# A change to a kernel

A Trainium2 kernel in Tile for eight cores. Each change is traced through the code before it is run; then its result is given, and at the end why.

## The inputs

From the reference program:

~~~python
kernel_name = 'mk_prb_d1_jaxref_r4_57c1df'
_drawn_inputs = setup_float32
def setup_float32(seed: int=0):
    np.random.seed(seed)
    _w = jnp.asarray
    def _L0_attn_setup():
        import jax, jax.numpy as jnp
        import numpy as np
        HEADS = 16
        DIM_HEAD = 64
        B, T, C = (4, 512, 256)
        def apply_rope(x):
            d = x.shape[-1]
            seq_len = x.shape[1]
            inv_freq = 1.0 / 10000.0 ** (jnp.arange(0, d, 2, dtype=jnp.float32) / d)
            pos = jnp.arange(seq_len, dtype=jnp.float32)
            ang = pos[:, None] * inv_freq[None, :]
            sin = jnp.sin(ang)[None]
            cos = jnp.cos(ang)[None]
            x1, x2 = (x[..., 0::2], x[..., 1::2])
            rot = jnp.stack([x1 * cos - x2 * sin, x1 * sin + x2 * cos], axis=-1)
            return rot.reshape(x.shape)
        key = jax.random.key(0)
        ks = jax.random.split(key, 6)
        inner = HEADS * DIM_HEAD
        w = 0.02
        return {'x': jax.random.normal(ks[0], (B, T, C), dtype=jnp.float32), 'Wq': jax.random.normal(ks[1], (C, inner), dtype=jnp.float32) * w, 'Wk': jax.random.normal(ks[2], (C, inner), dtype=jnp.float32) * w, 'Wv': jax.random.normal(ks[3], (C, inner), dtype=jnp.float32) * w, 'Wo': jax.random.normal(ks[4], (inner, C), dtype=jnp.float32) * w, 'bo': jnp.zeros((C,), dtype=jnp.float32)}
    _L0_attn_in = _L0_attn_setup()
    def _L0_ffn_setup():
        import jax, jax.numpy as jnp
        import numpy as np
        B, S, D, E, H, K = (64, 512, 256, 32, 1024, 8)
        key = jax.random.key(0)
        k0, k1, k2, k3 = jax.random.split(key, 4)
        x = jax.random.normal(k0, (B, S, D), jnp.float32)
        gate_w = jax.random.normal(k1, (E, D), jnp.float32) * (1.0 / np.sqrt(D))
        gate_b = jnp.zeros((E,), jnp.float32)
        w1 = jax.random.normal(k2, (E, D + 1, H), jnp.float32) * (1.0 / np.sqrt(D + 1))
        w2 = jax.random.normal(k3, (E, H + 1, D), jnp.float32) * (1.0 / np.sqrt(H + 1))
        return {'x': x, 'gate_w': gate_w, 'gate_b': gate_b, 'w1': w1, 'w2': w2}
    _L0_ffn_in = _L0_ffn_setup()
    _d = {'L0_attn_x': _L0_attn_in['x'], 'L0_attn_Wq': _L0_attn_in['Wq'], 'L0_attn_Wk': _L0_attn_in['Wk'], 'L0_attn_Wv': _L0_attn_in['Wv'], 'L0_attn_Wo': _L0_attn_in['Wo'], 'L0_attn_bo': _L0_attn_in['bo'], 'L0_ffn_gate_w': _L0_ffn_in['gate_w'], 'L0_ffn_gate_b': _L0_ffn_in['gate_b'], 'L0_ffn_w1': _L0_ffn_in['w1'], 'L0_ffn_w2': _L0_ffn_in['w2']}
    _x0 = _d['L0_attn_x']
    _d['L0_attn_x'] = jax.random.normal(jax.random.fold_in(jax.random.key(0), 1), (4, 1024, 256), dtype=_x0.dtype)
    del _x0
    return _d
def setup_float32(seed=0):
    import zlib
    import numpy as np
    out = dict(_drawn_inputs(seed))
    spreads = {'L0_attn_bo': (0.0, 0.1), 'L0_ffn_gate_b': (0.0, 0.1)}
    factors = {'L0_attn_Wq': 8.0, 'L0_attn_Wk': 8.0, 'L0_attn_Wv': 3.311, 'L0_attn_Wo': 3.303}
    for name, (base, spread) in spreads.items():
        noise = np.random.default_rng([zlib.crc32(name.encode()), seed]).standard_normal(out[name].shape)
        drawn = base * np.exp(spread * noise) if base else spread * noise
        out[name] = jnp.asarray(drawn.astype(out[name].dtype))
    for name, factor in factors.items():
        out[name] = (out[name] * factor).astype(out[name].dtype)
    return out
def setup_inputs():
    return {k: jnp.asarray(v).astype(jnp.bfloat16) for k, v in setup_float32(0).items()}
~~~

## The kernel

This version passes the check below.

~~~python
from contextlib import ExitStack
import numpy as np
import concourse.bass as bass
import concourse.tile as tile
from concourse import mybir
from concourse.libnrt import get_dma_mask_from_physical, PhysicalAddress
from concourse.replica_groups import logical_to_physical_core_id
BF = mybir.dt.bfloat16
F32 = mybir.dt.float32
ALU = mybir.AluOpType
ACTF = mybir.ActivationFunctionType
def input_shard_spec():
    return {
        "L0_attn_x": (("core_a", "core_b"), None, None),
        "L0_attn_Wq": (None, "hbm"),
        "L0_attn_Wk": (None, "hbm"),
        "L0_attn_Wv": (None, "hbm"),
        "L0_attn_Wo": ("hbm", None),
        "L0_ffn_gate_w": ("hbm", None),
        "L0_ffn_gate_b": ("hbm",),
        "L0_ffn_w1": (("hbm", "core_a", "core_b"), None, None),
        "L0_ffn_w2": (("hbm", "core_a", "core_b"), None, None),
    }
def _bf16(a):
    import ml_dtypes
    return np.ascontiguousarray(a.astype(ml_dtypes.bfloat16))
def _tables():
    d = np.arange(128) % 64
    inv = 1.0 / 10000.0 ** ((2.0 * (d // 2)) / 64.0)
    ang = inv.astype(np.float32)[:, None] * np.arange(1024, dtype=np.float32)[None, :]
    sign = np.where(d % 2 == 0, -1.0, 1.0)[:, None]
    return _bf16(np.stack([np.cos(ang), np.sin(ang) * sign], axis=1))
def kernel(tc, ins, outs):
    nc = tc.nc
    x_d = ins["L0_attn_x"]
    out_d = outs[0]
    T, C, HD = 1024, 256, 512
    NT = 8
    E = mybir.EngineType
    tab_d = nc.inline_tensor(_tables(), name="ropetab")
    id_d = nc.inline_tensor(_bf16(np.eye(128)), name="identm")
    es = ExitStack()
    with es:
        cpool = es.enter_context(tc.tile_pool(name="const", bufs=1))
        wpool = es.enter_context(tc.tile_pool(name="work", bufs=2))
        ptpool = es.enter_context(tc.tile_pool(name="pt", bufs=3))
        ps2 = es.enter_context(tc.tile_pool(name="ps2", bufs=3, space=bass.MemoryType.PSUM))
        ps1 = es.enter_context(tc.tile_pool(name="ps1", bufs=2, space=bass.MemoryType.PSUM))
        es.enter_context(tc.manual_schedule())
        def S2():
            return ps2.tile([128, 2, 512], F32, tag="s", name="s")
        def S1():
            return ps1.tile([128, 512], F32, tag="m", name="m")
        def S1b():
            return ps1.tile([128, 1024], BF, tag="m", name="mb")
        x_sb = cpool.tile([128, NT, C], BF, name="x_sb")
        x_v = x_d[:, :, :].rearrange("o (t p) c -> p (o t) c", p=128)
        ident = cpool.tile([128, 128], BF, name="ident")
        wq = cpool.tile([128, 2, HD], BF, name="wq")
        wk = cpool.tile([128, 2, HD], BF, name="wk")
        wv = cpool.tile([128, 2, HD], BF, name="wv")
        wqs = cpool.tile([128, 2, HD], BF, name="wqs")
        wks = cpool.tile([128, 2, HD], BF, name="wks")
        tab = cpool.tile([128, 2, T], BF, name="tab")
        gw = cpool.tile([16, C], BF, name="gw")
        gb = cpool.tile([16, 1], BF, name="gb")
        gbf = cpool.tile([16, 1], F32, name="gbf")
        wo = cpool.tile([128, 4, C], BF, name="wo")
        w1 = cpool.tile([128, 4, 2, 1024], BF, name="w1")
        w1b = cpool.tile([4, 1024], BF, name="w1b")
        w2 = cpool.tile([128, 4, 8, C], BF, name="w2")
        w2b = cpool.tile([4, C], BF, name="w2b")
        stats = cpool.tile([128, NT, 6], F32, name="stats")
        mv = cpool.tile([128, NT, 2], F32, name="mv")
        rstd = cpool.tile([128, NT], F32, name="rstd")
        nmr = cpool.tile([128, NT], F32, name="nmr")
        veps = cpool.tile([128, NT], F32, name="veps")
        mhalf = cpool.tile([128, 2], F32, name="mhalf")
        xn = cpool.tile([128, NT, C], BF, name="xn")
        xnT = cpool.tile([128, 2, T], BF, name="xnT")
        qz = cpool.tile([128, 2, 4, T], BF, name="qz")
        kt = cpool.tile([128, 4, T], BF, name="kt")
        v_sb = cpool.tile([128, NT, 8, 65], BF, name="v_sb")
        o_sb = cpool.tile([128, NT, HD], BF, name="o_sb")
        rec = cpool.tile([128, 4, 4, 4], F32, name="rec")
        mT = cpool.tile([128, T], BF, name="mT")
        oT = cpool.tile([128, C], BF, name="oT")
        m_tok = cpool.tile([128, NT, 16], BF, name="m_tok")
        snd1 = cpool.tile([128, 8, 8], BF, name="snd1")
        rcv1 = cpool.tile([128, 8, 8], BF, name="rcv1")
        snd2 = cpool.tile([128, 8, 8], BF, name="snd2")
        rcv2 = cpool.tile([128, 8, 8], BF, name="rcv2")
        gwT = cpool.tile([128, 2, 16], BF, name="gwT")
        ex = cpool.tile([16, T], F32, name="ex")
        rp = cpool.tile([16, T], F32, name="rp")
        lg = cpool.tile([16, T], F32, name="lg")
        mx = cpool.tile([16, 8], F32, name="mx")
        mxe = cpool.tile([16, 8], F32, name="mxe")
        nmx = cpool.tile([16, 1], F32, name="nmx")
        sm = cpool.tile([16, 1], F32, name="sm")
        rs = cpool.tile([16, 1], F32, name="rs")
        drs = cpool.tile([16, 16], BF, name="drs")
        mt = cpool.tile([128, 2, 4, 4], BF, name="mt")
        hT = cpool.tile([128, 128], BF, name="hT")
        orv = cpool.tile([128, 2, 4, 4], BF, name="orv")
        part = cpool.tile([128, NT, C], BF, name="part")
        half_in = cpool.tile([128, 4, C], BF, name="half_in")
        red = cpool.tile([128, 4, C], BF, name="red")
        fin = cpool.tile([128, 4, 8, C], BF, name="fin")
        half = cpool.tile([128, 128], BF, name="half")
        oneh = ident[0:4, 0:4].unsqueeze(2).to_broadcast([4, 4, 4])
        o_v = out_d[:, :, :].rearrange("b (t p) c -> p b t c", p=128)
        def ldw(w, n):
            return dict(out=w[:], in_=ins["L0_attn_" + n][:, :].rearrange("(c p) n -> p c n", p=128))
        def ld_tab(a, b, eng):
            eng.dma_start(out=tab[:, :, a:b], in_=tab_d[:, :, a:b])
        def ld_w1(e, c):
            nc.sync.dma_start(out=w1[:, e, c], in_=ins["L0_ffn_w1"][e, c * 128:(c + 1) * 128, :])
        def ld_w2(e, h):
            nc.sync.dma_start(out=w2[:, e, 4 * h:4 * h + 4], in_=ins["L0_ffn_w2"][e, 512 * h:512 * h + 512, :].rearrange("(k p) o -> p k o", p=128))
        def zero(eng, a, b):
            for h in range(2):
                eng.memset(qz[64 - 64 * h:128 - 64 * h, h, :, a:b], 0.0)
        def ln_a(k):
            sl = slice(2 * k, 2 * k + 2)
            for t in (2 * k, 2 * k + 1):
                nc.vector.bn_stats(out=stats[:, t, :], in_=x_sb[:, t, :])
            for t in (2 * k, 2 * k + 1):
                nc.vector.bn_aggr(out=mv[:, t, :], in_=stats[:, t, :])
            nc.vector.tensor_scalar(out=veps[:, sl], in0=mv[:, sl, 1], scalar1=1e-5, scalar2=None, op0=ALU.add)
            nc.gpsimd.tensor_tensor(out=rstd[:, sl], in0=veps[:, sl], in1=mhalf[:], op=ALU.pow)
        def ln_b(k, act=False, eng=None):
            sl = slice(2 * k, 2 * k + 2)
            nc.vector.scalar_tensor_tensor(out=nmr[:, sl], in0=mv[:, sl, 0], scalar=-1.0, in1=rstd[:, sl], op0=ALU.mult, op1=ALU.mult)
            for t in (2 * k, 2 * k + 1):
                if act and t % 2 == 1:
                    nc.scalar.activation(out=xn[:, t, :], in_=x_sb[:, t, :], func=ACTF.Identity, scale=rstd[:, t:t + 1], bias=nmr[:, t:t + 1])
                else:
                    (eng or nc.vector).tensor_scalar(out=xn[:, t, :], in0=x_sb[:, t, :], scalar1=rstd[:, t:t + 1], scalar2=nmr[:, t:t + 1], op0=ALU.mult, op1=ALU.add)
        def tr(k, act=False):
            tk = slice(256 * k, 256 * k + 256)
            tp = S1b()
            for c in range(2):
                for i2 in range(2):
                    o = (c * 2 + i2) * 128
                    nc.tensor.transpose(out=tp[:, o:o + 128], in_=xn[:, 2 * k + i2, c * 128:(c + 1) * 128], identity=ident[:])
            src = tp[:, 0:512].rearrange("p (c t) -> p c t", c=2)
            if act:
                nc.scalar.copy(out=xnT[:, :, tk], in_=src)
            else:
                nc.vector.tensor_copy(out=xnT[:, :, tk], in_=src)
        st = {}
        def pj_m(k, qi, p0=0, p1=4):
            tk = slice(256 * k, 256 * k + 256)
            w = (wq, wk)[qi]
            if p0 == 0:
                st["ps", k, qi] = S2()[:].rearrange("p a (b t) -> p (a b) t", b=2)
            pv = st["ps", k, qi]
            for p in range(p0, p1):
                for c in range(2):
                    nc.tensor.matmul(pv[:, p, :], w[:, c, p * 128:(p + 1) * 128], xnT[:, c, tk], start=(c == 0), stop=(c == 1))
        def pj_e(k, qi, p0=0, p1=4):
            if p0 == 0:
                for n in ("xt", "xr", "t1", "t2"):
                    st[n, k, qi] = wpool.tile([128, 4, 256], BF, tag=n, name=n, bufs=3 if n in ("xt", "xr") else 2)
            xt, xr = st["xt", k, qi][:, p0:p1], st["xr", k, qi][:, p0:p1]
            nc.scalar.copy(out=xt, in_=st["ps", k, qi][:, p0:p1])
            nc.sync.dma_start(out=xr[0::2], in_=xt[1::2])
            (nc.gpsimd if k < 1 else nc.sync).dma_start(out=xr[1::2], in_=xt[0::2])
        def rp_1(k, qi, p0=0, p1=4):
            tk = slice(256 * k, 256 * k + 256)
            nc.vector.tensor_tensor(out=st["t1", k, qi][:, p0:p1], in0=st["xt", k, qi][:, p0:p1], in1=tab[:, 0, tk].unsqueeze(1).to_broadcast([128, p1 - p0, 256]), op=ALU.mult)
        def rp_2(k, qi, p0=0, p1=4):
            tk = slice(256 * k, 256 * k + 256)
            t1, t2 = st["t1", k, qi][:, p0:p1], st["t2", k, qi][:, p0:p1]
            nc.vector.tensor_tensor(out=t2, in0=st["xr", k, qi][:, p0:p1], in1=tab[:, 1, tk].unsqueeze(1).to_broadcast([128, p1 - p0, 256]), op=ALU.mult)
            if qi == 1:
                nc.vector.tensor_tensor(out=kt[:, p0:p1, tk], in0=t1, in1=t2, op=ALU.add)
            else:
                for h in range(2):
                    r = slice(64 * h, 64 * h + 64)
                    nc.vector.tensor_tensor(out=qz[r, h, p0:p1, tk], in0=t1[r], in1=t2[r], op=ALU.add)
        def swp(qi, eng):
            for o in range(2):
                w, ws = (wq, wk)[qi], (wqs, wks)[qi]
                (eng.copy if eng is nc.scalar else eng.tensor_copy)(out=ws[:, :, o::2], in_=w[:, :, 1 - o::2])
        def pj0_m(qi, p0):
            pv = S2()[:].rearrange("p a (b t) -> p (a b) t", b=2)
            st["ps0", qi, p0] = pv
            for s in range(2):
                for p in range(2):
                    for c in range(2):
                        w = ((wq, wk), (wqs, wks))[s][qi]
                        nc.tensor.matmul(pv[:, 2 * s + p, :], w[:, c, (p0 + p) * 128:(p0 + p + 1) * 128], xnT[:, c, 0:256], start=(c == 0), stop=(c == 1))
        def pj0_e(qi, p0):
            st["xt0", qi, p0] = wpool.tile([128, 4, 256], BF, tag="xt", name="xt0", bufs=3)
            nc.scalar.copy(out=st["xt0", qi, p0], in_=st["ps0", qi, p0])
        def rp0(qi, p0):
            x0 = st["xt0", qi, p0][:].rearrange("p (s a) t -> p s a t", s=2)
            tt = wpool.tile([128, 2, 2, 256], BF, tag="t1", name="tt", bufs=2)
            nc.vector.tensor_tensor(out=tt[:], in0=x0, in1=tab[:, :, 0:256].unsqueeze(2).to_broadcast([128, 2, 2, 256]), op=ALU.mult)
            if qi == 1:
                nc.vector.tensor_tensor(out=kt[:, p0:p0 + 2, 0:256], in0=tt[:, 0], in1=tt[:, 1], op=ALU.add)
            else:
                for h in range(2):
                    r = slice(64 * h, 64 * h + 64)
                    nc.vector.tensor_tensor(out=qz[r, h, p0:p0 + 2, 0:256], in0=tt[r, 0], in1=tt[r, 1], op=ALU.add)
        def pv_m(k):
            ps = S2()
            for i2 in range(2):
                t = 2 * k + i2
                for c in range(2):
                    nc.tensor.matmul(ps[:, i2, :], xnT[:, c, t * 128:(t + 1) * 128], wv[:, c, :], start=(c == 0), stop=(c == 1))
            st["pv", k] = ps
        def pv_e(k):
            nc.scalar.copy(out=v_sb[:, 2 * k:2 * k + 2, :, 0:64], in_=st["pv", k][:].rearrange("p i (h d) -> p i h d", h=8))
        units = [(k, p, u) for k in range(4) for p in range(4) for u in [k] + list(range(k))]
        def s_mm(k, p, u):
            ps = S2()
            for jj in range(2):
                j = 2 * u + jj
                q0 = 256 * k + (128 if j == 2 * k + 1 else 0)
                N = 256 * (k + 1) - q0
                nc.tensor.matmul(
                    ps[:, jj, 0:2 * N].rearrange("p (i h q) -> p i h q", h=2, q=128),
                    kt[:, p, j * 128:(j + 1) * 128],
                    qz[:, :, p, q0:q0 + N].rearrange("p h (i q) -> p i h q", q=128), start=True, stop=True)
            st["s", k, p, u] = ps
        def s_exp(k, p, u):
            if u == k:
                st["pt", k, p] = ptpool.tile([128, 4096], BF, tag="pt", name="pt")
            pt = st["pt", k, p]
            W = 1024 if u < k else 768
            nc.scalar.activation(out=pt[:, 1024 * u:1024 * u + W], in_=st["s", k, p, u][:].rearrange("p a b -> p (a b)")[:, 0:W], func=ACTF.Exp, scale=0.125)
            if u == k:
                dv = pt[:, 1024 * k:1024 * k + 1024].rearrange("p (j b x) -> p j b x", j=2, x=128)[:, :, 0:2, :]
                nc.gpsimd.affine_select(out=dv, in_=dv, pattern=[[0, 2], [0, 2], [1, 128]], compare_op=ALU.is_ge, fill=0.0, base=0, channel_multiplier=-1)
        def blk(pt, k, j, i2, h):
            o = j * 512 + (256 if (i2 == 1 and j <= 2 * k) else 0) + h * 128
            return pt[:, o:o + 128]
        def av(k, p):
            pt = st["pt", k, p]
            ps = S1()
            pv = ps[:, 0:260].rearrange("p (n d) -> p n d", n=4)
            for i2 in range(2):
                i = 2 * k + i2
                for h in range(2):
                    for j in range(i + 1):
                        nc.tensor.matmul(pv[:, i2 * 2 + h, :], blk(pt, k, j, i2, h), v_sb[:, j, 2 * p + h, :], start=(j == 0), stop=(j == i))
            return lambda: av_norm(k, p, pv)
        def av_norm(k, p, pv):
            nc.vector.reciprocal(out=rec[:, p, k, :].unsqueeze(2), in_=pv[:, :, 64:65])
            nc.vector.tensor_tensor(
                out=o_sb[:, 2 * k:2 * k + 2, 128 * p:128 * p + 128].rearrange("p i (h d) -> p i h d", h=2),
                in0=pv[:, :, 0:64].rearrange("p (i h) d -> p i h d", i=2),
                in1=rec[:, p, k, :].rearrange("p (i h) -> p i h", i=2).unsqueeze(3).to_broadcast([128, 2, 2, 64]),
                op=ALU.mult)
        def av_part(k, p, u, first, last):
            pt = st["pt", k, p]
            if first:
                st["avp"] = S1()
            pv = st["avp"][:, 0:260].rearrange("p (n d) -> p n d", n=4)
            for i2 in range(2):
                i = 2 * k + i2
                for h in range(2):
                    js = [j for j in (2 * u, 2 * u + 1) if j <= i]
                    for j in js:
                        nc.tensor.matmul(pv[:, i2 * 2 + h, :], blk(pt, k, j, i2, h), v_sb[:, j, 2 * p + h, :], start=(first and i2 == 0 and h == 0 and j == js[0]), stop=(last and j == js[-1]), skip_group_check=True)
            if last:
                av_norm(k, p, pv)
        def rt_gw():
            tp = S1b()
            for c in range(2):
                nc.tensor.transpose(out=tp[:, c * 16:(c + 1) * 16], in_=gw[:, c * 128:(c + 1) * 128], identity=ident[0:16, 0:16])
            nc.vector.tensor_copy(out=gwT[:].rearrange("p c e -> p (c e)"), in_=tp[:, 0:32])
            nc.vector.tensor_copy(out=gbf[:], in_=gb[:])
        def rt_log():
            ps = S2()
            for n in range(2):
                for c in range(2):
                    nc.tensor.matmul(ps[0:16, n, :], gwT[:, c, :], xnT[:, c, n * 512:(n + 1) * 512], start=(c == 0), stop=(c == 1))
            st["lg"] = ps
        def rt_lge():
            nc.scalar.activation(out=lg[:].rearrange("p (a b) -> p a b", a=2), in_=st["lg"][0:16, :, :], func=ACTF.Identity, bias=gbf[:])
        def rt_max():
            nc.vector.max(out=mx[:], in_=lg[:])
            nc.vector.tensor_scalar(out=nmx[:], in0=mx[:, 0:1], scalar1=-1.0, scalar2=None, op0=ALU.mult)
        def rt_exp():
            nc.scalar.activation(out=ex[:], in_=lg[:], func=ACTF.Exp, bias=nmx[:], accum_out=sm[:])
            nc.scalar.activation(out=mxe[:], in_=mx[:], func=ACTF.Exp, bias=nmx[:])
        def rt_sel():
            nc.vector.match_replace(out=rp[:], in_to_replace=mxe[:], in_values=ex[:], imm_value=0.0)
            nc.vector.reciprocal(out=rs[:], in_=sm[:])
            nc.vector.tensor_scalar(out=drs[:], in0=ident[0:16, 0:16], scalar1=rs[:], scalar2=None, op0=ALU.mult)
        def rt_sub():
            nc.vector.tensor_tensor(out=mT[0:16, :], in0=ex[:], in1=rp[:], op=ALU.subtract)
        def rt_tok():
            ps = S1()
            for t in range(NT):
                nc.tensor.matmul(ps[:, t * 16:(t + 1) * 16], mT[0:16, t * 128:(t + 1) * 128], drs[:], start=True, stop=True)
            nc.vector.tensor_copy(out=m_tok[:].rearrange("p t e -> p (t e)"), in_=ps[:, 0:128])
        def rt_mrg():
            ps = S1()
            for c in range(2):
                for t in range(NT):
                    nc.tensor.matmul(ps[:, c * 16:(c + 1) * 16], xn[:, t, c * 128:(c + 1) * 128], m_tok[:, t, :], start=(t == 0), stop=(t == NT - 1))
            for hh in range(2):
                nc.vector.tensor_copy(
                    out=snd1[:].rearrange("p (b s) (c e) -> p b s c e", s=2, c=2)[:, :, hh],
                    in_=ps[:, 0:32].rearrange("p (c b e) -> p b c e", c=2, b=4))
        def ffn_in():
            nc.vector.tensor_copy(
                out=mt[:].rearrange("p c e b -> p b c e").unsqueeze(2),
                in_=rcv1[:].rearrange("p (b s) (c e) -> p b s c e", s=2, c=2)[:, :, bass.ds(hh_v, 1)])
        def ffn_1(e):
            if e == 0:
                st["h"] = S2()
            ps = st["h"][:, 0, :]
            if e == 0:
                for k in range(8):
                    nc.tensor.matmul(ps[:, k * 16:(k + 1) * 16], w1b[:, k * 128:(k + 1) * 128], oneh, start=(k == 0), stop=False, skip_group_check=True)
            for k in range(8):
                o = (k * 4 + e) * 4
                for c in range(2):
                    nc.tensor.matmul(ps[:, o:o + 4], w1[:, e, c, k * 128:(k + 1) * 128], mt[:, c, e, :], start=False, stop=(c == 1), skip_group_check=True)
        def ffn_g():
            nc.scalar.activation(out=hT[:], in_=st["h"][:, 0, 0:128], func=ACTF.Gelu)
        def ffn_2():
            ps = S1()
            for c in range(2):
                nc.tensor.matmul(ps[:, c * 16:(c + 1) * 16], w2b[:, c * 128:(c + 1) * 128], oneh, start=(c == 0), stop=False, skip_group_check=True)
            for c in range(2):
                for e in range(4):
                    o = (c * 4 + e) * 4
                    for k in range(8):
                        nc.tensor.matmul(ps[:, o:o + 4], w2[:, e, k, c * 128:(c + 1) * 128], hT[:, (k * 4 + e) * 4:(k * 4 + e) * 4 + 4], start=False, stop=(k == 7), skip_group_check=True)
            for hh in range(2):
                nc.vector.tensor_copy(
                    out=snd2[:].rearrange("p (b s) (c e) -> p b s c e", s=2, c=2)[:, :, hh],
                    in_=ps[:, 0:32].rearrange("p (c e b) -> p b c e", c=2, e=4))
        def ffn_back():
            nc.vector.tensor_copy(
                out=orv[:].rearrange("p c b e -> p b c e").unsqueeze(2),
                in_=rcv2[:].rearrange("p (b s) (c e) -> p b s c e", s=2, c=2)[:, :, bass.ds(hh_v, 1)])
            tp = S1b()
            for c in range(2):
                nc.tensor.transpose(out=tp[0:16, c * 128:(c + 1) * 128], in_=orv[:, c].rearrange("p b e -> p (b e)"), identity=ident[:])
            nc.vector.tensor_scalar(out=oT[0:16, :], in0=tp[0:16, 0:256], scalar1=rs[:], scalar2=None, op0=ALU.mult)
        def ft(i):
            tp = S1b()
            for p in range(4):
                nc.tensor.transpose(out=tp[:, p * 128:(p + 1) * 128], in_=o_sb[:, i, p * 128:(p + 1) * 128], identity=ident[:])
            ot = wpool.tile([128, 4, 128], BF, tag="ot", name="ot", bufs=6)
            nc.vector.tensor_copy(out=ot[:].rearrange("p k q -> p (k q)"), in_=tp[:, 0:512])
            st["ot", i] = ot
        def psum_out(i, pv, ps_, first, last):
            if first:
                nc.tensor.matmul(pv, mT[:, i * 128:(i + 1) * 128], oT[:], start=True, stop=False, skip_group_check=True)
            for n, (w_, p) in enumerate(ps_):
                nc.tensor.matmul(pv, w_, wo[:, p, :], start=False, stop=(last and n == len(ps_) - 1), skip_group_check=True)
        def fw(i):
            pv = S1()[:, 0:C]
            psum_out(i, pv, [(st["ot", i][:, p, :], p) for p in range(4)], True, True)
            nc.vector.scalar_tensor_tensor(out=part[:, i, :], in0=x_sb[:, i, :], scalar=0.5, in1=pv, op0=ALU.mult, op1=ALU.add)
        def last_t(p0, p1):
            tp = S1b()
            w = (p1 - p0) * 128
            for i2 in range(2):
                for p in range(p0, p1):
                    o = i2 * w + (p - p0) * 128
                    nc.tensor.transpose(out=tp[:, o:o + 128], in_=o_sb[:, 6 + i2, p * 128:(p + 1) * 128], identity=ident[:])
            ot = wpool.tile([128, 2, p1 - p0, 128], BF, tag="otl%d" % p0, name="otl", bufs=1)
            nc.vector.tensor_copy(out=ot[:].rearrange("p i k q -> p (i k q)"), in_=tp[:, 0:2 * w])
            st["otl", p0] = ot
        def last_x():
            st["acc"] = S2()
            for i2 in range(2):
                nc.tensor.matmul(st["acc"][:, i2, 0:C], half[:], x_sb[:, 6 + i2, :], start=True, stop=False, skip_group_check=True)
                nc.tensor.matmul(st["acc"][:, i2, 0:C], mT[:, (6 + i2) * 128:(7 + i2) * 128], oT[:], start=False, stop=False, skip_group_check=True)
        def last_w(p0, p1):
            for i2 in range(2):
                psum_out(6 + i2, st["acc"][:, i2, 0:C], [(st["otl", p0][:, i2, p - p0, :], p) for p in range(p0, p1)], False, False)
        def last_end():
            tp = S1b()
            ot = wpool.tile([128, 2, 128], BF, tag="ote", name="ote", bufs=1)
            for i2 in range(2):
                nc.tensor.transpose(out=tp[:, i2 * 128:(i2 + 1) * 128], in_=o_sb[:, 6 + i2, 384:512], identity=ident[:])
            nc.vector.tensor_copy(out=ot[:].rearrange("p i q -> p (i q)"), in_=tp[:, 0:256])
            for i2 in range(2):
                psum_out(6 + i2, st["acc"][:, i2, 0:C], [(ot[:, i2, :], 3)], False, True)
            for i2 in range(2):
                (nc.vector.tensor_copy if i2 else nc.scalar.copy)(out=part[:, 6 + i2, :], in_=st["acc"][:, i2, 0:C])
        with tc.collective(replica_groups=[list(range(8))], shared_outs=[rcv1[:], rcv2[:], half_in[:], fin[:]], sems=10) as cc:
            sems = cc.sems
            def a2a_1():
                cc.remote_dma_broadcast_einops(rcv1[:], snd1[:], remote_sem=sems[0], rearrange="R p S f -> S p R f")
                cc.wait_inc(sems[0], 16, acquire=[rcv1[:]])
            def a2a_2():
                cc.remote_dma_broadcast_einops(rcv2[:], snd2[:], remote_sem=sems[1], rearrange="R p S f -> S p R f")
                cc.wait_inc(sems[1], 16, acquire=[rcv2[:]])
            def core(arm, r):
                return logical_to_physical_core_id(arm.logical - arm.logical % 8 + r, arm.node_id_4)
            def p2p(arm, out, in_, r, sem):
                dst = core(arm, r)
                pa = PhysicalAddress.from_phys(dst, node_id=arm.node_id_4)
                cc.remote_dma(out, in_, remote_sem=sem, pid=pa.pnc, routing_id=pa.rid, dma_engine_mask=get_dma_mask_from_physical(arm.pa.phys, dst))
            def arrivals(arm, srcs, r):
                return sum(get_dma_mask_from_physical(core(arm, q), core(arm, r)).bit_count() for q in srcs)
            def send(k):
                for arm in tc.SwitchCoreId([E.Pool], n=256):
                    me = arm.logical % 8
                    p2p(arm, half_in[:, k], part[:, 2 * k + 1 - me % 2], me ^ 1, sems[2 + k])
                    cc.wait_inc(sems[2 + k], arrivals(arm, [me ^ 1], me), acquire=[half_in[:, k]])
            def add(k):
                nc.vector.tensor_tensor(out=red[:, k].unsqueeze(1), in0=part[:, 2 * k:2 * k + 2][:, bass.ds(hh_v, 1)], in1=half_in[:, k].unsqueeze(1), op=ALU.add)
            def gather(k):
                for arm in tc.SwitchCoreId([E.Pool], n=256):
                    me = arm.logical % 8
                    p2p(arm, fin[:, k, me], red[:, k], 0, sems[6 + k])
                    if me == 0:
                        cc.wait_inc(sems[6 + k], arrivals(arm, range(8), 0), acquire=[fin[:, k]])
            def store(k):
                for arm in tc.SwitchCoreId([E.SP] + [E.Activation] * (k == 3), n=256):
                    if arm.logical % 8 == 0:
                        for t in range(2):
                            (nc.scalar if k == 3 and t else nc.sync).dma_start(out=o_v[:, :, 2 * k + t, :], in_=fin[:, k].rearrange("p (b t) c -> p b t c", t=2)[:, :, t, :])
            def ld_bias():
                nc.sync.dma_start(out=w1b[:], in_=ins["L0_ffn_w1"][:, 256, :])
                nc.sync.dma_start(out=w2b[:], in_=ins["L0_ffn_w2"][:, 1024, :])
                nc.sync.dma_start(out=wo[:], in_=ins["L0_attn_Wo"][:, :].rearrange("(k p) n -> p k n", p=128))
            warm = cpool.tile([128, 512], BF, name="warm")
            nc.vector.memset(warm[:], 0.0)
            zero(nc.vector, 0, 256)
            nc.sync.dma_start(out=x_sb[:, 0:2, :], in_=x_v[:, 0:2, :])
            nc.scalar.dma_start(**ldw(wk, "Wk"))
            nc.scalar.dma_start(**ldw(wq, "Wq"))
            nc.sync.dma_start(out=ident[:], in_=id_d[:, :])
            ld_tab(0, 256, nc.sync)
            nc.scalar.dma_start(out=x_sb[:, 2:4, :], in_=x_v[:, 2:4, :])
            nc.sync.dma_start(**ldw(wv, "Wv"))
            nc.sync.dma_start(out=x_sb[:, 4:8, :], in_=x_v[:, 4:8, :])
            ld_tab(256, 1024, nc.sync)
            nc.gpsimd.memset(mhalf[:], -0.5)
            nc.gpsimd.memset(mT[:], 0.5)
            nc.gpsimd.memset(oT[:], 0.0)
            pid = nc.vector.partition_id()
            hh_v = nc.vector.snap(pid % 2)
            wps = S2()
            for _ in range(9):
                nc.tensor.matmul(wps[:, 0, :], warm[:, 0:128], warm[:], start=True, stop=True)
            ln_a(0)
            swp(1, nc.vector)
            swp(0, nc.scalar)
            ln_b(0)
            ln_a(1)
            nc.gpsimd.memset(v_sb[:, :, :, 64:65], 1.0)
            tr(0, act=True)
            pj0_m(1, 0)
            pj0_e(1, 0)
            pj0_m(0, 0)
            pj0_e(0, 0)
            ln_b(1)
            rp0(1, 0)
            ln_a(2)
            pj0_m(1, 2)
            pj0_e(1, 2)
            tr(1)
            rp0(0, 0)
            pj0_m(0, 2)
            pj0_e(0, 2)
            zero(nc.gpsimd, 256, 512)
            rp0(1, 2)
            rp0(0, 2)
            pv_m(0)
            pv_e(0)
            ld_w1(0, 0)
            ld_w1(0, 1)
            ln_a(3)
            ln_b(2, eng=nc.gpsimd)
            pj_m(1, 0)
            pj_e(1, 0)
            pj_m(1, 1)
            pj_e(1, 1)
            tr(2)
            pv_m(1)
            pv_e(1)
            pj_m(2, 0)
            pj_e(2, 0)
            zero(nc.gpsimd, 512, 1024)
            ln_b(3, eng=nc.gpsimd)
            nc.gpsimd.tensor_scalar(out=half[:], in0=ident[:], scalar1=0.5, scalar2=None, op0=ALU.mult)
            nc.sync.dma_start(out=gw[:], in_=ins["L0_ffn_gate_w"][:, :])
            nc.sync.dma_start(out=gb[:], in_=ins["L0_ffn_gate_b"][:].unsqueeze(1))
            nc.sync.dma_start(out=oT[32:33, :], in_=ins["L0_attn_bo"][:].unsqueeze(0))
            ld_w1(1, 0)
            plan = {
                0: [(rp_1, 1, 0), (rp_2, 1, 0), (pj_m, 2, 1)],
                1: [(rp_1, 1, 1), (rp_2, 1, 1), (pj_e, 2, 1), (ld_w1, 1, 1), (tr, 3)],
                2: [(rt_gw,), (rt_log,), (rp_1, 2, 0), (ld_w1, 2, 0)],
                3: [(rt_lge,), (rp_2, 2, 0), (pv_m, 2), (ld_w1, 2, 1)],
                4: [(pv_e, 2), (rt_max,), (rp_1, 2, 1), (ld_w1, 3, 0)],
                5: [(ld_bias,), (ld_w2, 0, 0), (ld_w2, 0, 1), (ld_w2, 1, 0), (rp_2, 2, 1), (pj_m, 3, 0), (ld_w1, 3, 1)],
                6: [(rt_exp,), (ld_w2, 1, 1), (ld_w2, 2, 0), (ld_w2, 2, 1), (ld_w2, 3, 0), (ld_w2, 3, 1), (pj_e, 3, 0), (pj_m, 3, 1)],
                7: [(rt_sel,), (pj_e, 3, 1)],
                8: [(rt_sub,), (pv_m, 3)],
                9: [(rt_tok,), (pv_e, 3), (rp_1, 3, 0)],
                10: [(rt_mrg,), (a2a_1,)],
                11: [(rp_2, 3, 0), (ft, 0)],
                12: [(ffn_in,), (ft, 1)],
                13: [(ffn_1, 0), (rp_1, 3, 1)],
                14: [(ffn_1, 1), (rp_2, 3, 1)],
                15: [(ffn_1, 2)],
                16: [(ffn_1, 3)],
                17: [(ft, 2)],
                18: [(ffn_g,), (ft, 3)],
                19: [(ffn_2,), (a2a_2,)],
                23: [(ffn_back,)],
                24: [(fw, 0)],
                25: [(fw, 1), (send, 0), (ft, 4)],
                26: [(fw, 2), (ft, 5)],
                27: [(fw, 3), (send, 1), (add, 0), (gather, 0)],
                29: [(fw, 4)],
                30: [(fw, 5), (send, 2), (add, 1), (gather, 1), (store, 0)],
                33: [(add, 2), (gather, 2), (store, 1)],
                34: [(last_x,)],
                35: [(last_t, 0, 2), (store, 2)],
                37: [(last_w, 0, 2), (av_part, 3, 3, 3, True, False), (last_t, 2, 3)],
                38: [(av_part, 3, 3, 0, False, False), (last_w, 2, 3)],
                39: [(av_part, 3, 3, 1, False, False)],
            }
            n = len(units)
            due = []
            s_mm(*units[0])
            s_mm(*units[1])
            for i in range(n):
                if i + 2 < n:
                    s_mm(*units[i + 2])
                s_exp(*units[i])
                norms = []
                while due and due[0][0] <= i:
                    norms.append(av(*due.pop(0)[1]))
                if i >= 34:
                    for f in norms:
                        f()
                    norms = []
                if i + 1 < n and units[i + 1][:2] != units[i][:2]:
                    due.append((i + 2 if units[i][0] == 0 else i + 1, units[i][:2]))
                for f, *args in plan.get(i, []):
                    f(*args)
                for f in norms:
                    f()
            av_part(3, 3, 2, False, True)
            last_end()
            send(3)
            add(3)
            gather(3)
            store(3)
~~~

## The check

Each version is built for the chip and then run in the instruction-level simulator with its race detector on. The run must end, and the outputs must be finite and agree with the reference within bounds. A version can fail by a data race, a semaphore race, a deadlock, NaN or inf, wrong values, a read of memory that it has not written, or a refusal by the build. The simulator fills memory that was never written with NaN and refuses most reads of bytes that still belong to an earlier tile. Tile gives a tile its slot at its first write; tiles of one tag take their slots in the order in which the code first writes them, while other ready work may be reordered; a deadlock over slots is found when the kernel is built. The race detector takes semaphore waits and drains, with what follows from them, as order. Queue order serves between TensorE's matmuls and transposes, except in the row-tile case below; on another engine it does not order a compute instruction's write after an earlier compute instruction's read, whatever the distance. It also counts as data races, when nothing orders them, two engines on one PSUM bank and 32-partition quadrant, reads included; two matmuls from different row tiles of one tiling mode into one bank and quadrant; and two Pool instructions in which different Q7 cores both read or both write the same 16 partitions, the cores being counted from each operand's start partition. A wait on an engine's compute instruction covers its earlier compute instructions. Most reads of SBUF or PSUM bytes last written under another tensor's name are refused, padding included.

## Change 1, to the kernel above

~~~diff
--- before.py
+++ after.py
@@ -461,66 +461,56 @@
             pj0_e(0, 0)
             ln_b(1)
             rp0(1, 0)
-            ln_a(2)
+            tr(1, act=True)
+            rp0(0, 0)
             pj0_m(1, 2)
             pj0_e(1, 2)
-            tr(1)
-            rp0(0, 0)
+            ln_a(2)
             pj0_m(0, 2)
             pj0_e(0, 2)
-            zero(nc.gpsimd, 256, 512)
             rp0(1, 2)
             rp0(0, 2)
-            pv_m(0)
-            pv_e(0)
-            ld_w1(0, 0)
-            ld_w1(0, 1)
-            ln_a(3)
+            zero(nc.gpsimd, 256, 512)
             ln_b(2, eng=nc.gpsimd)
-            pj_m(1, 0)
-            pj_e(1, 0)
-            pj_m(1, 1)
-            pj_e(1, 1)
-            tr(2)
-            pv_m(1)
-            pv_e(1)
-            pj_m(2, 0)
-            pj_e(2, 0)
-            zero(nc.gpsimd, 512, 1024)
-            ln_b(3, eng=nc.gpsimd)
-            nc.gpsimd.tensor_scalar(out=half[:], in0=ident[:], scalar1=0.5, scalar2=None, op0=ALU.mult)
-            nc.sync.dma_start(out=gw[:], in_=ins["L0_ffn_gate_w"][:, :])
-            nc.sync.dma_start(out=gb[:], in_=ins["L0_ffn_gate_b"][:].unsqueeze(1))
-            nc.sync.dma_start(out=oT[32:33, :], in_=ins["L0_attn_bo"][:].unsqueeze(0))
-            ld_w1(1, 0)
+            def aux():
+                nc.gpsimd.tensor_scalar(out=half[:], in0=ident[:], scalar1=0.5, scalar2=None, op0=ALU.mult)
+                nc.sync.dma_start(out=gw[:], in_=ins["L0_ffn_gate_w"][:, :])
+                nc.sync.dma_start(out=gb[:], in_=ins["L0_ffn_gate_b"][:].unsqueeze(1))
+                nc.sync.dma_start(out=oT[32:33, :], in_=ins["L0_attn_bo"][:].unsqueeze(0))
+            pre = {
+                0: [(pj_m, 1, 1), (pj_m, 1, 0)],
+                1: [(tr, 2), (pv_m, 0)],
+                2: [(pv_m, 1), (pj_m, 2, 1)],
+                3: [(pj_m, 2, 0)],
+            }
             plan = {
-                0: [(rp_1, 1, 0), (rp_2, 1, 0), (pj_m, 2, 1)],
-                1: [(rp_1, 1, 1), (rp_2, 1, 1), (pj_e, 2, 1), (ld_w1, 1, 1), (tr, 3)],
-                2: [(rt_gw,), (rt_log,), (rp_1, 2, 0), (ld_w1, 2, 0)],
-                3: [(rt_lge,), (rp_2, 2, 0), (pv_m, 2), (ld_w1, 2, 1)],
-                4: [(pv_e, 2), (rt_max,), (rp_1, 2, 1), (ld_w1, 3, 0)],
-                5: [(ld_bias,), (ld_w2, 0, 0), (ld_w2, 0, 1), (ld_w2, 1, 0), (rp_2, 2, 1), (pj_m, 3, 0), (ld_w1, 3, 1)],
-                6: [(rt_exp,), (ld_w2, 1, 1), (ld_w2, 2, 0), (ld_w2, 2, 1), (ld_w2, 3, 0), (ld_w2, 3, 1), (pj_e, 3, 0), (pj_m, 3, 1)],
-                7: [(rt_sel,), (pj_e, 3, 1)],
-                8: [(rt_sub,), (pv_m, 3)],
-                9: [(rt_tok,), (pv_e, 3), (rp_1, 3, 0)],
-                10: [(rt_mrg,), (a2a_1,)],
-                11: [(rp_2, 3, 0), (ft, 0)],
-                12: [(ffn_in,), (ft, 1)],
-                13: [(ffn_1, 0), (rp_1, 3, 1)],
-                14: [(ffn_1, 1), (rp_2, 3, 1)],
-                15: [(ffn_1, 2)],
-                16: [(ffn_1, 3)],
-                17: [(ft, 2)],
-                18: [(ffn_g,), (ft, 3)],
-                19: [(ffn_2,), (a2a_2,)],
-                23: [(ffn_back,)],
-                24: [(fw, 0)],
-                25: [(fw, 1), (send, 0), (ft, 4)],
-                26: [(fw, 2), (ft, 5)],
-                27: [(fw, 3), (send, 1), (add, 0), (gather, 0)],
-                29: [(fw, 4)],
-                30: [(fw, 5), (send, 2), (add, 1), (gather, 1), (store, 0)],
+                0: [(pj_e, 1, 1), (rp_1, 1, 1)],
+                1: [(pj_e, 1, 0), (ln_a, 3), (rp_1, 1, 0), (pv_e, 0), (rp_2, 1, 1), (aux,), (ld_w1, 0, 0), (ld_w1, 0, 1)],
+                2: [(rp_2, 1, 0), (pv_e, 1), (ln_b, 3, False, nc.gpsimd), (ld_w1, 1, 0)],
+                3: [(pj_e, 2, 1), (zero, nc.gpsimd, 512, 1024), (ld_w1, 1, 1)],
+                4: [(pj_e, 2, 0), (tr, 3), (rp_1, 2, 1), (ld_w1, 2, 0)],
+                5: [(rt_gw,), (rt_log,), (rp_1, 2, 0), (ld_w1, 2, 1)],
+                6: [(rt_lge,), (rp_2, 2, 1), (pv_m, 2), (ld_w1, 3, 0)],
+                7: [(pv_e, 2), (rt_max,), (rp_2, 2, 0), (ld_w1, 3, 1), (ld_bias,)],
+                8: [(rt_exp,), (pj_m, 3, 1), (ld_w2, 0, 0), (ld_w2, 0, 1), (ld_w2, 1, 0), (pj_e, 3, 1)],
+                9: [(rt_sel,), (ld_w2, 1, 1), (ld_w2, 2, 0), (ld_w2, 2, 1), (pj_m, 3, 0), (pj_e, 3, 0)],
+                10: [(rt_sub,), (rt_tok,), (ld_w2, 3, 0), (ld_w2, 3, 1), (pv_m, 3), (pv_e, 3)],
+                11: [(rt_mrg,), (a2a_1,), (rp_1, 3, 1), (ft, 0)],
+                12: [(rp_1, 3, 0), (rp_2, 3, 1), (ft, 1)],
+                13: [(ffn_in,), (rp_2, 3, 0)],
+                14: [(ffn_1, 0), (ffn_1, 1)],
+                15: [(ffn_1, 2), (ffn_1, 3)],
+                16: [(ft, 2)],
+                17: [(ffn_g,), (ft, 3)],
+                18: [(ffn_2,), (a2a_2,)],
+                22: [(ffn_back,)],
+                23: [(fw, 0)],
+                24: [(fw, 1), (send, 0)],
+                25: [(fw, 2), (ft, 4)],
+                26: [(fw, 3), (send, 1), (add, 0), (gather, 0)],
+                27: [(ft, 5)],
+                28: [(fw, 4)],
+                29: [(fw, 5), (send, 2), (add, 1), (gather, 1), (store, 0)],
                 33: [(add, 2), (gather, 2), (store, 1)],
                 34: [(last_x,)],
                 35: [(last_t, 0, 2), (store, 2)],
@@ -533,6 +523,8 @@
             s_mm(*units[0])
             s_mm(*units[1])
             for i in range(n):
+                for f, *args in pre.get(i, []):
+                    f(*args)
                 if i + 2 < n:
                     s_mm(*units[i + 2])
                 s_exp(*units[i])
~~~

### Trace

1. The hunks, in order:
 - Prologue: `tr(1)` becomes `tr(1, act=True)` and moves, with `rp0(0, 0)`, before `pj0_m(1, 2)`. `ln_a(2)` and `zero(nc.gpsimd, 256, 512)` move later. This touches tag "m", `xnT`, `stats` and `qz`.
 - Prologue: `pv_m(0)`, `pv_m(1)`, `pj_m(1, ·)`, `pj_m(2, 0)`, `tr(2)`, `ln_a(3)`, `ln_b(3)`, `zero(512, 1024)` and several loads leave it. This touches PSUM tag "s" (3 slots of 2 banks), tags "xt", "xr", "t1", "t2", and `kt`, `qz`, `v_sb`.
 - `aux()` wraps the `half` product and the loads of `gw`, `gb` and `oT[32:33]`.
 - A new `pre` table holds matmul groups for trips 0 to 3.
 - `plan` entries 0 to 30 are rewritten. The rope, routing, FFN, `ft`, `fw` and exchange calls shift, while semaphores and shapes stay.
 - The loop runs `pre.get(i, [])` before `s_mm(*units[i + 2])`.

2. Prologue. `tr(1, act=True)` reads `xn` tiles 2 and 3, written by `ln_b(1)` just above. It copies PSUM to SBUF with `nc.scalar.copy`, which is legal for ScalarE. `pj0_m` reads only `xnT[:, c, 0:256]`, from `tr(0)`. `ln_b(2, eng=nc.gpsimd)` follows `ln_a(2)` in code, so `rstd` and `mv` for tiles 4 and 5 exist. No fault here.

3. Slots of tag "s". Are the five groups before the first exp a cycle? The code writes s0, s1, pj11, pj10, s2, then at trip 1 pv0 and s3, then at trip 2 pv1, pj21 and s4, then pj20 and s5. With three slots:
 - pj10 needs s0's slot, freed by `s_exp` 0.
 - s2 needs pj11's, freed by `pj_e(1, 1)`.
 - pv0 needs s1's, freed by `s_exp` 1.
 - s3 needs pj10's, freed by `pj_e(1, 0)`.
 - pv1 needs pv0's, freed by `pv_e(0)`.
 - pj21 needs s2's, freed by `s_exp` 2.
 - s4 needs pv1's, freed by `pv_e(1)`.
 - pj20 needs s3's, freed by `s_exp` 3.
 - s5 needs pj21's, freed by `pj_e(2, 1)`.

 ScalarE runs exp0, pj_e11, exp1, pj_e10, pv_e0, exp2, pv_e1, exp3, pj_e21, exp4, pj_e20. Each item reads a PE group earlier than the one it releases, and exp3, which also needs the `pt` slot read by `av(0, 0)`, releases pj20, emitted after that call. There is no cycle.

4. Work tags. `pj_e` runs (1,1), (1,0), (2,1), (2,0), (3,1), (3,0). With three "xt" and "xr" buffers, (2,0) at trip 4 needs (1,1), whose last reader `rp_2(1, 1)` is in trip 1. (3,1) at trip 8 needs (1,0), read in trip 2, and (3,0) at trip 9 needs (2,1), read by `rp_2(2, 1)` in trip 6. "t1" has two buffers: its fourth, (2,0) in trip 5, needs (1,0), read in trip 2, and the third, (2,1) in trip 4, needs (1,1), read in trip 1. This closes.

5. The score reads. `units` gives four units for k=0 (0 to 3), eight for k=1 (4 to 11), twelve for k=2 (12 to 23) and sixteen for k=3 (24 to 39). Trip i emits `s_mm(*units[i + 2])` before `s_exp` and before `plan`. The first k=1 unit is 4, `(1, 0, 1)`, emitted at i=2. For j=2 it has q0=256, N=256; for j=3, q0=384, N=128. It reads
 `kt[:, p, j * 128:(j + 1) * 128]` with p=0, columns 256:512, and
 `qz[:, :, p, q0:q0 + N]` with columns 256:512, all 128 partitions, both h.

6. Who writes `kt[:, 0, 256:512]`? `rp_2(1, 1)` with qi=1, in `plan[1]`, emitted in trip 1. That is before trip 2, so it closes.

7. Who writes `qz[:, :, 0, 256:512]`? `zero(nc.gpsimd, 256, 512)` writes `qz[64 - 64 * h:128 - 64 * h, h, :, a:b]`: partitions 64:128 for h=0 and 0:64 for h=1. The other halves, `r = slice(64 * h, 64 * h + 64)`, come only from `rp_2(1, 0)` with qi=0. The new table has `2: [(rp_2, 1, 0), ...]`, and `plan[2]` runs after `s_mm(*units[4])` in the same trip. Could `pre` supply it earlier? `pre` holds only `pj_m`, `tr` and `pv_m`. Could `rp0` supply it? It writes columns 0:256 only. The old table had `(rp_2, 1, 0)` in `plan[0]`, two trips before the read.

8. Could scheduling put the write first? Dependencies follow the order in which the code accesses the tile. The read comes first, so `rp_2(1, 0)` becomes a write after a read and is made to wait for it. The read has no producer to wait for in those halves. The two accesses are therefore ordered, and no race arises; the order is the wrong one. `qz` is a bufs=1 const tile with its own bytes, and nothing wrote these earlier, so they hold the fill of never-written memory.

9. Consequence. The matmul contracts over all 128 partitions, so the unwritten half of each h enters every score column of unit 4. `s_exp` would carry NaN to `pt`, then `av(1, 0)` to `o_sb`. Units 5 onward are emitted at i=3 or later, after `plan[2]`, and read a filled `qz`. Only unit 4 meets the gap.

10. Later first reads:
 - Unit 12 is emitted at i=10, after `rp_2(2, 1)` at 6 and `rp_2(2, 0)` at 7.
 - Unit 24 is emitted at i=22, after 12 and 13.
 - `av(0, 0)` at 2 follows `pv_e(0)` at 1; `av(1, 0)` at 6 follows `pv_e(1)` at 2.
 - `rt_log` at 5 follows `tr(3)` at 4 and `rt_gw` in the same list; `gw` is loaded by `aux` at 1.
 - `ft(4)` at 25 follows the last k=2 norm at 24.
 - `fw(0)` at 23 follows `ffn_back` at 22.
 - The sends still follow the `fw` calls they carry, and waits move with them.

 These close.

11. Weighing. The build finds a legal slot order (steps 3 and 4), and no new operand is illegal. The one fault, certain on every schedule, is step 7: `s_mm(1, 0, 1)` reads half of `qz[..., 256:512]` before its only writer. NaN in the result would be its consequence; the read itself is met first. The forecast is a read of never-written memory.

Verdict before the run: it reads memory that it has not written, or goes out of bounds (chance of passing: 3 in 100).

### Result

The version read memory that it had not written, or went out of bounds.

~~~text
concourse.bass_interp.WorkerFailure: Worker process crashed during simulation: 1 (exit code 1), 2 (exit code 1), 3 (exit code 1), 4 (exit code 1), 5 (exit code 1), 6 (exit code 1), 7 (exit code 1), 8 (exit code 1)
Worker 1 raised RuntimeError: Attempt to read data for sbuf tensor qz_135 (id: 30) accessed memory that's partially uninitialized
(The other workers' errors are in this exception's `raised`, and on stderr.)
~~~

## Trying a fix

Steps 5 and 7 found this fault. The message's `qz_135`, partially uninitialized, is the tile that `s_mm(1, 0, 1)` reads in trip 2 before `rp_2(1, 0)` fills its columns 256:512. A repair must put that call before unit 4; the end of `plan[1]` does so, after its inputs.

~~~diff
--- before.py
+++ after.py
@@ -486,6 +486,6 @@
             plan = {
                 0: [(pj_e, 1, 1), (rp_1, 1, 1)],
-                1: [(pj_e, 1, 0), (ln_a, 3), (rp_1, 1, 0), (pv_e, 0), (rp_2, 1, 1), (aux,), (ld_w1, 0, 0), (ld_w1, 0, 1)],
-                2: [(rp_2, 1, 0), (pv_e, 1), (ln_b, 3, False, nc.gpsimd), (ld_w1, 1, 0)],
+                1: [(pj_e, 1, 0), (ln_a, 3), (rp_1, 1, 0), (pv_e, 0), (rp_2, 1, 1), (aux,), (ld_w1, 0, 0), (ld_w1, 0, 1), (rp_2, 1, 0)],
+                2: [(pv_e, 1), (ln_b, 3, False, nc.gpsimd), (ld_w1, 1, 0)],
                 3: [(pj_e, 2, 1), (zero, nc.gpsimd, 512, 1024), (ld_w1, 1, 1)],
                 4: [(pj_e, 2, 0), (tr, 3), (rp_1, 2, 1), (ld_w1, 2, 0)],
~~~

With the call in `plan[1]`, both live halves of `qz` for columns 256:512 are written before unit 4 is emitted, and the zero halves already were. VectorE's order does not change, since nothing for it stood between the two places. The new wait of unit 4 leads back only to `pj_e(1, 0)` and its DMAs, so no slot cycle appears. Later first reads close as well; a race or slip that the stop hid is the remaining risk. Chance of passing: 88 in 100.

The patched version passed the check.

The pass confirms that the write now precedes unit 4's read. The patch cures the fault and keeps the change; it gives up only the late place of `rp_2(1, 0)`. Directly behind `(rp_2, 1, 1)` in `plan[1]` would serve too. It was not run on a chip. The forecast's "leads back only to `pj_e(1, 0)` and its DMAs" is false: `rp_2(1, 0)` also reads `t1` from `rp_1(1, 0)`, and `tab`.

## Why change 1 failed

Tile draws dependencies from the order in which the code accesses a tile, so a writer placed after its reader becomes a write that waits for the read; the rule is applied to the printed code order. Before change 1, the call in `plan[0]` protected these lines. A chip would be harmed as well (not run): the matmul would contract stale SBUF bytes into the scores.

The trace in hindsight. The forecast of change 1 was right, by the right cause. Step 7 decided it, with step 8 showing why scheduling could not rescue it; both hold.

Step 4 counts only the tiles of `pj_e`. Tag "xt" also has four earlier `xt0` tiles from `pj0_e`, and tag "t1" has four earlier `tt` tiles from `rp0`. They do not change the predecessors that the step names, and the patched version passed with the same order of first writes in these tags.

To carry over. When a producer is moved to another trip or list, check for every part of a tile that a consumer reads that its writer stands before that read in code order, counting the consumer's look-ahead (`units[i + 2]`) and whether the list runs before or after the consumer within a trip.
